# A change to a kernel

A Trainium2 kernel in raw Bass. Each change is traced through the code before it is run; then its result is given, and at the end why.

## The inputs

From the reference program:

~~~python
kernel_name = 'mk_vit_tower_d4_tok_img256_r4_e3ad93'
~~~

The reference program's inputs, by name, type and shape:

~~~text
x: float32 [4, 64, 64, 64]
L0_tok_norm_w: float32 [64]
L0_tok_norm_b: float32 [64]
L0_tok_fc_w: float32 [1, 64]
L0_tok_fc_b: float32 [1]
L0_attn_W_fx: float32 [512, 64]
L0_attn_b_fx: float32 [512]
L0_attn_W_x: float32 [512, 64]
L0_attn_b_x: float32 [512]
L0_attn_W_slice: float32 [64, 64]
L0_attn_b_slice: float32 [64]
L0_attn_temperature: float32 [1, 8, 1, 1]
L0_attn_hy_in_w: float32 [1168, 512]
L0_attn_hy_conv_w: float32 [640, 3]
L0_attn_hy_conv_b: float32 [640]
L0_attn_hy_dt_bias: float32 [8]
L0_attn_hy_A_log: float32 [8]
L0_attn_hy_D: float32 [8]
L0_attn_hy_fcD_w: float32 [8, 512]
L0_attn_hy_norm_w: float32 [512]
L0_attn_hy_out_w: float32 [512, 512]
L0_attn_out_w: float32 [64, 512]
L0_attn_out_b: float32 [64]
L0_ffn_Wr: float32 [64, 8]
L0_ffn_br: float32 [8]
L0_ffn_W1: float32 [8, 64, 128]
L0_ffn_b1: float32 [8, 128]
L0_ffn_W2: float32 [8, 128, 64]
L0_ffn_b2: float32 [8, 64]
L0_ffn_gamma: float32 [64]
L0_ffn_beta: float32 [64]
L1_attn_ln_w: float32 [2, 64]
L1_attn_ln_b: float32 [2, 64]
L1_attn_in_w: float32 [2, 256, 64]
L1_attn_out_w: float32 [2, 64, 128]
L1_attn_conv_w_f: float32 [2, 128, 4]
L1_attn_conv_b_f: float32 [2, 128]
L1_attn_xproj_w_f: float32 [2, 48, 128]
L1_attn_dt_w_f: float32 [2, 128, 16]
L1_attn_dt_b_f: float32 [2, 128]
L1_attn_A_log_f: float32 [2, 128, 16]
L1_attn_Dp_f: float32 [2, 128]
L1_attn_conv_w_r: float32 [2, 128, 4]
L1_attn_conv_b_r: float32 [2, 128]
L1_attn_xproj_w_r: float32 [2, 48, 128]
L1_attn_dt_w_r: float32 [2, 128, 16]
L1_attn_dt_b_r: float32 [2, 128]
L1_attn_A_log_r: float32 [2, 128, 16]
L1_attn_Dp_r: float32 [2, 128]
L1_attn_normf_w: float32 [64]
L1_attn_normf_b: float32 [64]
L1_ffn_attention_mask: float32 [8, 1, 1, 1024]
L1_ffn_wr: float32 [64, 1]
L1_ffn_br: float32 [1]
L1_ffn_w1: float32 [64, 256]
L1_ffn_b1: float32 [256]
L1_ffn_w2: float32 [256, 64]
L1_ffn_b2: float32 [64]
L2_attn_A: float32 [64]
L2_attn_Bv: float32 [64]
L2_attn_C: float32 [64, 48]
L2_attn_M: float32 [48, 8, 1]
L2_attn_M_phi_plus: float32 [24, 64, 64]
L2_attn_M_phi_minus: float32 [24, 64, 64]
L2_ffn_router_w1: float32 [64, 32]
L2_ffn_router_b1: float32 [32]
L2_ffn_router_w2: float32 [32, 6]
L2_ffn_router_b2: float32 [6]
L2_ffn_expert_w1: float32 [6, 64, 64]
L2_ffn_expert_b1: float32 [6, 64]
L2_ffn_expert_w2: float32 [6, 64, 64]
L2_ffn_expert_b2: float32 [6, 64]
L2_ffn_expert_w3: float32 [6, 64, 64]
L2_ffn_expert_b3: float32 [6, 64]
L3_attn_A_diag: float32 [64]
L3_attn_B: float32 [64, 64, 2]
L3_attn_C: float32 [64, 64, 2]
L3_attn_D: float32 [64]
L3_attn_dt: float32 [64]
L3_ffn_Wq_pk: float32 [64, 512]
L3_ffn_pk_keys: float32 [2, 64, 8, 32]
L3_ffn_Wq: float32 [64, 512]
L3_ffn_keys_table: float32 [32768, 64]
L3_ffn_values_table: float32 [32768, 64]
L3_ffn_Wo: float32 [512, 64]
~~~

## The kernel

This version passes the check below. Parts that the changes do not touch are left out, as marked.

~~~python
from contextlib import ExitStack
import numpy as np
import concourse.bass as bass
from concourse import mybir
ALU = mybir.AluOpType
ACT = mybir.ActivationFunctionType
F32 = mybir.dt.float32
I32 = mybir.dt.int32
U32 = mybir.dt.uint32
AX = mybir.AxisListType.X
P = 128
B, D, SEQ = 4, 64, 2048
TOK = B * SEQ
NT = TOK // P
TPB = SEQ // P
CH = 512
# ... lines 17 to 35 left out
    def sb(self, name, shape, dt=F32):
        return self.ctx.enter_context(self.nc.sbuf_tensor(f"{self.name}_{name}", list(shape), dt))
    def ps(self, name, shape, dt=F32):
        return self.ctx.enter_context(self.nc.psum_tensor(f"{self.name}_{name}", list(shape), dt))
    def sem(self, name, pool_dma=False):
        self.sems.append(self.ctx.enter_context(self.nc.semaphore(f"{self.name}_{name}")))
        if pool_dma:
            self.pool_sems.append(self.sems[-1])
        return self.sems[-1]
# ... lines 45 to 48 left out
def norm_turn(nc, name, h, hn, ident, hT=None, ln=None):
# ... lines 50 to 55 left out
        block = s.ctx.enter_context(nc.Block())
# ... lines 57 to 100 left out
            def _(pe):
                for c in range(NC):
                    pe.wait_ge(normed, c // (NC // B) + 1)
                    if c >= 2:
                        pe.wait_ge(copied, c - 1)
                    for a in range(4):
                        last = pe.transpose(turned[c % 2][:, a, :], hn[:, 4 * c + a, :], ident[:])
                    last.then_inc(turns, 1)
            if hT.shape[0] > D:
                @block.gpsimd
                def _(pool):
                    pool.memset(hT[D:D + 1, :], 1.0)
# ... lines 113 to 118 left out
SIDE = 64 * 64
NX = B * SIDE // P
XPB = SIDE // P
def select_top(nc, name, score, keep, k, ones, upper, rank=None):
    cols = score.shape[2]
    with Scope(nc, name) as s:
# ... lines 125 to 129 left out
        total = s.ps("total", [P, B])
        below, column = s.ps("below", [P, B, cols]), s.ps("column", [P, B, cols])
        counted, summed, marked, ranked = s.sem("counted"), s.sem("summed"), s.sem("marked"), s.sem("ranked")
        block = s.ctx.enter_context(nc.Block())
        n_counts, n_ranks = 33, 1 if rank is None else 2
        @block.tensor
        def _(pe):
            for i in range(n_counts):
                pe.wait_ge(counted, i + 1)
                pe.matmul(total[:], ones[:], count[:], start=True, stop=True).then_inc(summed, 1)
# ... lines 140 to 207 left out
            def _(dve):
                for b in range(B):
                    dve.tensor_scalar(place[:, b, :], rank[:, b, :], float(b * SEQ - 1 - 2 * TOK), None, ALU.add)
                dve.drain()
                dve.tensor_tensor(place[:], place[:], keep[:], ALU.mult)
                dve.drain()
                dve.tensor_scalar(row[:], place[:].rearrange("p b c -> p (b c)"), float(2 * TOK), None,
                                  ALU.add).then_inc(found, 1)
            @block.gpsimd
            def _(pool):
                pool.wait_ge(found, 1)
                for t in range(NX):
                    pool.indirect_dma_start(kept, bass.IndirectOffsetOnAxis(ap=row[:, t:t + 1], axis=0), xt[:, t, :],
                                            None, bounds_check=TOK - 1, oob_is_err=False).then_inc(moved, 16)
                pool.wait_ge(moved, 16 * NX)
            @block.sync
            def _(sp):
                sp.wait_ge(moved, 16 * NX)
                sp.dma_start(h[:], kept.rearrange("(t p) d -> p t d", p=P)).then_inc(loaded, 16)
                sp.wait_ge(loaded, 16)
def image_scores(nc, A, xt, score, ident):
    rows = A["l0_rows"]
    with Scope(nc, "l0i") as s:
        img, par = s.sb("img", [D, 2, SIDE]), s.sb("par", [P, 3 * D + 1])
# ... lines 232 to 238 left out
        block = s.ctx.enter_context(nc.Block())
        G = XPB // 8
        @block.sync
        def _(sp):
            sp.dma_start(par[:], rows.broadcast_to((P, 3 * D + 1))).then_inc(loaded, 16)
            for b in range(B):
                if b >= 2:
                    sp.wait_ge(turns, G * (b - 1))
                sp.dma_start(img[:, b % 2, :], A["l0_x"][b]).then_inc(imaged[b % 2], 16)
# ... lines 248 to 260 left out
        def _(act):
            for k in range(B * G):
                act.wait_ge(turns, k + 1)
                act.activation(xt[:, 8 * k:8 * k + 8, :], turned[k % 2][:], ACT.Copy).then_inc(copied, 1)
            act.wait_ge(ready, 1)
            act.activation(var[:], var[:], ACT.Sqrt).then_inc(rooted, 1)
# ... lines 267 to 296 left out
HD, GS, HI = 8, 64, 512
NSTATE, HK = 64, 3
CJ = HI // P
CIN = 2 * HI + 2 * NSTATE + 2 * HD
BL = B * GS
# ... lines 302 to 310 left out
def slice_weights(nc, A, h, ident, ones, swT, raw):
    with Scope(nc, "pw") as s0:
# ... lines 313 to 315 left out
        with Scope(nc, "pf") as s:
# ... lines 317 to 322 left out
            def _(sp):
                sp.dma_start(wx[:], A["p_wx"]).then_inc(loaded, 16)
                sp.dma_start(wsl[:], A["p_wslice"]).then_inc(loaded, 16)
                sp.dma_start(bsl[:], A["p_bslice"]).then_inc(loaded, 16)
                sp.dma_start(temp[:], A["p_temp"].broadcast_to((D + 1, HD))).then_inc(loaded, 16)
            @block.tensor
            def _(pe):
                pe.wait_ge(loaded, 64)
                for n in range(HD):
                    pe.matmul(F[:, n, :], wx[:, n, :], wsl[:], start=True, stop=True).then_inc(folded, 1)
# ... lines 333 to 344 left out
        with nc.Fori(0, B) as b:
            with Scope(nc, "pb") as u:
# ... lines 347 to 350 left out
                T = u.ps("T", [D, CH])
# ... lines 352 to 359 left out
                def _(pool):
                    pool.memset(haug[:, :, D:D + 1], 1.0)
                    pool.drain()
                    pool.memset(hTt[D:D + 1], 1.0).then_inc(copied, 1)
                    pool.drain()
                    pool.tensor_copy(haug[:, :, 0:D], hn_b[:, b]).then_inc(copied, 1)
# ... lines 366 to 445 left out
def mixer_inputs(nc, A, ident, raw, xcv, zs, dt_dram, dA_dram):
    with Scope(nc, "qi") as s0:
# ... lines 448 to 458 left out
            def _(sp):
                sp.dma_start(wfx[:], A["q_wfx"]).then_inc(loaded, 16)
# ... lines 461 to 482 left out
            def _(act):
                for b in range(B):
                    act.wait_ge(flipped, b + 1)
                    act.activation(rawT[:, b, :], R[0:D + 1, b, :], ACT.Copy).then_inc(copied, 1)
# ... lines 487 to 501 left out
        with Scope(nc, "qp") as s:
            inw = s.sb("inw", [P, CJ, CIN])
            cpar, dpar = s.sb("cpar", [P, CJ + 2, HK + 1]), s.sb("dpar", [2 * HD, 3])
            pad = s.sb("pad", [P, CJ + 2, B, GS + HK - 1])
            dt, e, q, r, dA = (s.sb(n, [2 * HD, BL]) for n in ("dt", "e", "q", "r", "dA"))
            X = s.ps("X", [P, CJ + 2, BL])
            Z = s.ps("Z", [GS, B, HI])
            T = s.ps("T", [2 * HD, BL])
            loaded, made, zeroed, copied, convd = (s.sem(n) for n in ("loaded", "made", "zeroed", "copied", "convd"))
            mag, softd, negd, stored = (s.sem(n) for n in ("mag", "softd", "negd", "stored"))
# ... lines 512 to 514 left out
            def _(sp):
                sp.dma_start(inw[:], A["q_inw"]).then_inc(loaded, 16)
# ... lines 517 to 519 left out
                sp.dma_start(dt_dram, dt[:]).then_inc(stored, 16)
                sp.wait_ge(mag, 5)
                sp.dma_start(dA_dram, dA[:]).then_inc(stored, 16)
                sp.wait_ge(stored, 32)
            @block.gpsimd
            def _(pool):
                pool.memset(pad[:], 0.0).then_inc(zeroed, 1)
            @block.tensor
            def _(pe):
                pe.wait_ge(loaded, 48)
                for k in range(CJ):
                    last = pe.matmul(T[:], inw[:, k, CIN - 2 * HD:CIN], uT[:, k, :], start=(k == 0), stop=(k == CJ - 1))
                last.then_inc(made, 1)
                for g, m in groups:
                    at = HI + (g * P if g <= CJ else HI + NSTATE)
                    for k in range(CJ):
                        last = pe.matmul(X[0:m, g, :], inw[:, k, at:at + m], uT[:, k, :], start=(k == 0),
                                         stop=(k == CJ - 1))
                last.then_inc(made, 1)
                for b in range(B):
                    for k in range(CJ):
                        last = pe.matmul(Z[:, b, :], uT[:, k, b * GS:(b + 1) * GS], inw[:, k, 0:HI], start=(k == 0),
# ... lines 542 to 544 left out
            def _(act):
# ... lines 546 to 557 left out
                act.activation(dA[:], dt[:], ACT.Exp, scale=dpar[:, 2:3]).then_inc(mag, 1)
                act.wait_ge(zeroed, 1)
                act.wait_ge(made, 2)
                for g, m in groups:
                    act.activation(pad[0:m, g, :, HK - 1:], X[0:m, g, :].rearrange("p (b l) -> p b l", b=B),
# ... lines 563 to 569 left out
            def _(dve):
# ... lines 571 to 586 left out
                for g, m in groups:
                    dve.wait_ge(copied, g + 1)
                    dve.tensor_scalar(xcv[0:m, g], pad[0:m, g, :, 0:GS], cpar[0:m, g, 0:1], None, ALU.mult)
                    for i in range(1, HK):
                        dve.drain()
                        last = dve.scalar_tensor_tensor(xcv[0:m, g], pad[0:m, g, :, i:i + GS], cpar[0:m, g, i:i + 1],
                                                        xcv[0:m, g], ALU.mult, ALU.add)
                    last.then_inc(convd, 1)
def mixer_scan(nc, A, ident, xcv, zs, dt_dram, dA_dram, ow):
    with Scope(nc, "qs") as s:
        dts = s.sb("dts", [GS, 2 * HD, B])
        dA = s.sb("dA", [GS, 2, 2 * HD, GS])
# ... lines 599 to 604 left out
        hyw, outw = s.sb("hyw", [P, CJ, HI]), s.sb("outw", [P, CJ, D])
# ... lines 606 to 609 left out
        params, decayed = s.sem("params"), [s.sem(f"decayed{i}") for i in range(2)]
# ... lines 611 to 613 left out
        block = s.ctx.enter_context(nc.Block())
        dA_b = dA_dram.rearrange("h (b l) -> b h l", b=B)
        @block.sync
        def _(sp):
            sp.dma_start(fcd[:], A["q_fcd"]).then_inc(params, 16)
            sp.dma_start(rows[:], A["q_rows"].broadcast_to((GS, HD + HI))).then_inc(params, 16)
            sp.dma_start(hyw[:], A["q_hyw"]).then_inc(params, 16)
            sp.dma_start(outw[:], A["q_outw"]).then_inc(params, 16)
            with nc.allow_non_contiguous_dma(reason="dt with slices on partitions: 4096 values"):
                sp.dma_start(dts[:], dt_dram.rearrange("h (b l) -> l h b", b=B)).then_inc(params, 16)
            for b in range(B):
                if b >= 2:
                    sp.wait_ge(mixed, b - 1)
                sp.dma_start(dA[:, b % 2], dA_b[b:b + 1].broadcast_to((GS, 2 * HD, GS))).then_inc(decayed[b % 2], 16)
        @block.tensor
        def _(pe):
# ... lines 630 to 658 left out
            for b in range(B):
                for n in range(HD):
                    j, lo = n // 2, n % 2 * D
                    last = pe.matmul(O1[lo:lo + D, j, b * GS:(b + 1) * GS], otT[lo:lo + D, j, b * GS:(b + 1) * GS],
                                     outw[lo:lo + D, j, :], start=True, stop=True)
            last.then_inc(last_out, 1)
        @block.scalar
        def _(act):
            for b in range(B):
                act.wait_ge(meaned, b + 1)
                act.activation(ms[:], ms[:], ACT.Sqrt).then_inc(rooted, 1)
                act.wait_ge(flipped, b + 1)
                act.activation(ygT[:, :, b * GS:(b + 1) * GS], G1[:], ACT.Copy).then_inc(copied, 1)
        @block.vector
        def _(dve):
            dve.tensor_copy(eye[:], bm(ident[0:GS, 0:GS], HD))
            dve.wait_ge(params, 80)
            for b in range(B):
                dve.wait_ge(decayed[b % 2], 16 * (b // 2 + 1))
                d = dA[:, b % 2]
# ... lines 679 to 728 left out
def read_back(nc, A, h, swT, ow):
    with Scope(nc, "pr") as s:
        ob = s.sb("ob", [P, D])
        Y = [s.ps(f"Y{i}", [P, 8, D]) for i in range(2)]
        loaded, made, added = s.sem("loaded"), s.sem("made"), s.sem("added")
        block = s.ctx.enter_context(nc.Block())
        @block.sync
        def _(sp):
            sp.dma_start(ob[:], A["p_ob"].broadcast_to((P, D))).then_inc(loaded, 16)
        @block.tensor
        def _(pe):
            for t in range(NT):
                g = t // 8
                if t % 8 == 0 and g >= 2:
                    pe.wait_ge(added, g - 1)
# ... lines 744 to 749 left out
        def _(dve):
            dve.wait_ge(loaded, 16)
            dve.tensor_tensor(h[:], h[:], bm(ob[:], NT), ALU.add)
            dve.drain()
            for g in range(NT // 8):
                dve.wait_ge(made, g + 1)
                dve.tensor_tensor(h[:, 8 * g:8 * g + 8, :], h[:, 8 * g:8 * g + 8, :], Y[g % 2][:],
                                  ALU.add).then_inc(added, 1)
E0, F0, K0 = 8, 128, 2
CAPACITY = float(-(-TOK * 5 // (4 * E0)))
def l0_ffn(nc, A, h, ident, ones, upper, dram):
    with Scope(nc, "l0f") as s0:
        hn, hT = s0.sb("hn", [P, NT, D]), s0.sb("hT", [D, TOK])
# ... lines 763 to 765 left out
        par = s0.sb("par", [P, 2 * D])
        norm_turn(nc, "l0fn", h, hn, ident, hT)
        route(nc, A, hT, ones, ident, chosen, rows1, rows2, par)
        hT_b = hT[:].rearrange("d (b n) -> d b n", b=B)
        hn_b = hn[:].rearrange("p (b t) d -> p b t d", b=B)
        out_b = out[:].rearrange("p (b t) d -> p b t d", b=B)
        with nc.Fori(0, B) as b:
            with Scope(nc, "l0b") as u:
# ... lines 774 to 779 left out
                T = [u.ps(f"T{i}", [P, 4, D]) for i in range(2)]
# ... lines 781 to 857 left out
        norm_turn(nc, "l0fm", out, hn, ident, None, (par[:, 0:D], par[:, D:2 * D]))
# ... lines 859 to 861 left out
            def _(dve):
                dve.tensor_tensor(h[:], h[:], hn[:], ALU.add)
def route(nc, A, hT, ones, ident, chosen, rows1, rows2, par):
    with Scope(nc, "l0r") as s:
        wr, br, sel = s.sb("wr", [D, E0]), s.sb("br", [B, E0]), s.sb("sel", [B, B, P])
# ... lines 867 to 874 left out
        block = s.ctx.enter_context(nc.Block())
        n_par = par.shape[1]
        @block.sync
        def _(sp):
            sp.dma_start(wr[:], A["l0f_wr"]).then_inc(loaded, 16)
            sp.dma_start(br[:], A["l0f_br"].broadcast_to((B, E0))).then_inc(loaded, 16)
            sp.dma_start(sel[:], A["l0f_sel"]).then_inc(loaded, 16)
            sp.dma_start(par[:], A["l0f_rows"].broadcast_to((P, n_par))).then_inc(loaded, 16)
            sp.wait_ge(loaded, 64)
        @block.gpsimd
        def _(pool):
            pool.iota(lane_i[:], [[1, 1]], base=0, channel_multiplier=1).then_inc(iotad, 1)
        @block.tensor
        def _(pe):
# ... lines 889 to 894 left out
            for b in range(B):
                last = pe.matmul(wide[:, b, :], sel[:, b, :], pick[:], start=True, stop=True)
            last.then_inc(made, 1)
        @block.scalar
        def _(act):
            for i in range(2):
                act.wait_ge(ready, i + 1)
                act.activation(p[:], p[:], ACT.Exp, accum_out=red[:, 1:2]).then_inc(expd, 1)
            act.wait_ge(ready, 3)
            act.activation(sh[:, 1:2], sh[:, 1:2], ACT.Exp).then_inc(expd, 1)
        @block.vector
        def _(dve):
# ... lines 907 to 915 left out
            dve.tensor_reduce(mean[:], hT[:].rearrange("d (b n) -> d b n", b=B), AX, ALU.add)
            dve.drain()
            dve.tensor_scalar(mean[:], mean[:], 1.0 / SEQ, None, ALU.mult).then_inc(meaned, 1)
# ... lines 919 to 923 left out
            dve.tensor_scalar(scale[:], load[:], float(SEQ) / CAPACITY, 1.0, ALU.mult, ALU.max)
# ... lines 925 to 946 left out
            for i, n in enumerate((D, F0)):
                dve.tensor_scalar(place[:, i], wide[:, :, 0:K0], float(n), lane[:], ALU.mult, ALU.add)
            dve.drain()
            dve.tensor_copy(rows1[:], place[:, 0])
            dve.tensor_copy(rows2[:], place[:, 1])
DI, DS, DR, DC, LAYERS = 2 * D, 16, 16, 4, 2
A_MAX = 82.0
BF16 = mybir.dt.bfloat16
BASE = 32
def l1_attn(nc, A, h, ident, dram):
    with Scope(nc, "l1a") as s0:
        hh = s0.sb("hh", [P, NT, D])
        rows = s0.sb("rows", [P, (2 * LAYERS + 2) * D])
        with Scope(nc, "l1p") as s:
            loaded = s.sem("loaded")
            block = s.ctx.enter_context(nc.Block())
            @block.sync
            def _(sp):
                sp.dma_start(rows[:], A["l1a_rows"].broadcast_to((P, rows.shape[1]))).then_inc(loaded, 16)
                sp.wait_ge(loaded, 16)
        def row(i):
            return rows[:, i * D:(i + 1) * D]
# ... lines 969 to 977 stand in the diff
            @block.vector
            def _(dve):
                dve.tensor_tensor(h[:], h[:], hh[:], ALU.add)
def make_selectors(nc, ident, sel):
    with Scope(nc, "l1s") as s:
        hot = s.sb("hot", [P, 2 * DS])
        block = s.ctx.enter_context(nc.Block())
        @block.vector
        def _(dve):
            dve.tensor_tensor(hot[:], ident[:, 32:64], ident[:, 64:96], ALU.add)
            dve.drain()
# ... lines 989 to 995 stand in the diff
        par, negA = s.sb("par", [DI, 2, PD]), s.sb("negA", [DI, 2, DS])
        xpw, dtw = s.sb("xpw", [DI, 2, P]), s.sb("dtw", [DR, 2, DI])
        with Scope(nc, f"m{layer}p") as u:
            loaded, capped, raised = u.sem("loaded"), u.sem("capped"), u.sem("raised")
            block = u.ctx.enter_context(nc.Block())
            @block.sync
            def _(sp):
                for dst, src in ((inw, "inw"), (outw, "outw"), (par, "par"), (xpw, "xpw"), (dtw, "dtw")):
                    sp.dma_start(dst[:], A["l1a_" + src][layer]).then_inc(loaded, 16)
            @block.vector
            def _(dve):
                dve.wait_ge(loaded, 80)
                dve.tensor_scalar(negA[:], par[:, :, DC + 3:DC + 3 + DS], A_MAX, None, ALU.min).then_inc(capped, 1)
                dve.wait_ge(raised, 1)
                dve.tensor_scalar(negA[:], negA[:], -1.0, None, ALU.mult)
            @block.scalar
            def _(act):
# ... lines 1013 to 1044 stand in the diff
            pool.memset(x[:, pad + SEQ:], 0.0).then_inc(zeroed, 1)
            for r in range(2):
                pool.wait_ge(rounded, 4 * r + 4)
                pool.tensor_tensor(listf[64:P, r], listf[64:P, r], split[64:P, r], ALU.subtract).then_inc(left, 1)
# ... lines 1049 to 1062 stand in the diff
            for c in range(4):
                for a in range(4):
                    last = pe.transpose(W[0:D, 1, c * CH + a * P:c * CH + (a + 1) * P], turn_me[:, 4 * c + a, :],
                                        ident[:])
                last.then_inc(flipped, 1)
            for c in range(4):
                pe.wait_ge(turned, c + 1)
                pe.matmul(W[:, 0, ch(c)], inw[:, 0:DI], hT[:, ch(c)], start=True, stop=True)
                pe.matmul(W[:, 1, ch(c)], inw[:, DI:2 * DI], hT[:, ch(c)], start=True, stop=True).then_inc(projected, 1)
            for r in range(2):
                for c in range(4):
                    pe.wait_ge(silud, 4 * r + c + 1)
                    pe.matmul(W[:, r, ch(c)], xpw[:, r, :], xc[:, r, ch(c)], start=True, stop=True).then_inc(listed, 1)
                for c in range(4):
                    pe.wait_ge(rounded, 4 * r + c + 1)
# ... lines 1078 to 1097 stand in the diff
                    last = pe.matmul(W[:, 0, t * D:(t + 1) * D], ysum[:, t * P:(t + 1) * P], outw[:],
                                     start=True, stop=True)
            last.then_inc(out, 1)
        @block.scalar
        def _(act):
            act.activation(turn_me, hh_b[:, b], ACT.Copy).then_inc(fetched, 1)
            for c in range(4):
                act.wait_ge(flipped, c + 1)
                act.activation(hT[:, ch(c)], W[0:D, 1, ch(c)], ACT.Copy).then_inc(turned, 1)
            act.wait_ge(zeroed, 1)
            for c in range(4):
                act.wait_ge(projected, c + 1)
                act.activation(x[:, pad + c * CH:pad + (c + 1) * CH], W[:, 0, ch(c)], ACT.Copy).then_inc(taken, 1)
            act.activation(gate[:], W[:, 1], ACT.Silu)
            for r in range(2):
                for c in range(4):
                    act.wait_ge(convd, 4 * r + c + 1)
                    act.activation(xc[:, r, ch(c)], work[r][:, ch(c)], ACT.Silu,
                                   bias=par[:, r, DC:DC + 1]).then_inc(silud, 1)
                for c in range(4):
                    act.wait_ge(listed, 4 * r + c + 1)
                    act.activation(listf[:, r, ch(c)], W[:, r, ch(c)], ACT.Copy)
                    act.activation(split[:, r, ch(c)], W[:, r, ch(c)], ACT.Copy).then_inc(rounded, 1)
                for c in range(4):
                    act.wait_ge(dtraw, 4 * r + c + 1)
                    act.activation(dt[:, r, ch(c)], W[:, r, ch(c)], ACT.Identity, bias=par[:, r, DC + 1:DC + 2])
                    act.activation(dtx[:, r, ch(c)], W[:, r, ch(c)], ACT.Abs,
                                   bias=par[:, r, DC + 1:DC + 2]).then_inc(mag, 1)
                act.drain()
                for c in range(4):
                    act.activation(dtx[:, r, ch(c)], dtx[:, r, ch(c)], ACT.Exp, scale=-1.0)
                act.drain()
                for c in range(4):
                    act.activation(dA[:, r, ch(c)], dtx[:, r, ch(c)], ACT.Ln, bias=1.0).then_inc(logd, 1)
                act.wait_ge(left, r + 1)
                act.activation(split[64:P, r], listf[64:P, r], ACT.Copy).then_inc(rounded2, 1)
            act.wait_ge(dtd, 8)
# ... lines 1135 to 1141 stand in the diff
                                   scale=par[:, k, DC + 2:DC + 3]).then_inc(direct, 1)
        @block.vector
        def _(dve):
            def conv(r):
                for c in range(4):
                    dve.wait_ge(taken, c + 1 if r == 0 else 4)
                    for i in range(DC):
                        at = (i if r == 0 else 2 * pad - i) + c * CH
                        if i == 0:
                            dve.tensor_scalar(work[r][:, ch(c)], x[:, at:at + CH], par[:, r, 0:1], None, ALU.mult)
                        else:
                            dve.drain()
                            last = dve.scalar_tensor_tensor(work[r][:, ch(c)], x[:, at:at + CH], par[:, r, i:i + 1],
                                                            work[r][:, ch(c)], ALU.mult, ALU.add)
                    last.then_inc(convd, 1)
            conv(0)
            conv(1)
            for r in range(2):
                for c in range(4):
                    w = work[r][:, ch(c)]
                    dve.wait_ge(logd, 4 * r + c + 1)
                    dve.tensor_scalar(w, dtx[:, r, ch(c)], 1.0, -1.0, ALU.add, ALU.add)
                    dve.drain()
                    dve.tensor_tensor(w, dtx[:, r, ch(c)], w, ALU.subtract)
                    dve.drain()
                    dve.tensor_tensor(w, w, dA[:, r, ch(c)], ALU.add)
                    dve.drain()
                    dve.scalar_tensor_tensor(dt[:, r, ch(c)], dt[:, r, ch(c)], 0.0, w, ALU.max, ALU.add).then_inc(dtd, 1)
                    dve.drain()
# ... lines 1171 to 1193 stand in the diff
HID1 = 4 * D
def l1_ffn(nc, A, h, ident, ones, upper, dram):
    keep_n = SEQ // 2 - 1
    with Scope(nc, "l1f") as s0:
        hn, hT = s0.sb("hn", [P, NT, D]), s0.sb("hT", [D, TOK])
        weight, keep = s0.sb("weight", [P, B, TPB]), s0.sb("keep", [P, B, TPB])
        par = s0.sb("par", [P, 2 * D + 1])
        norm_turn(nc, "l1fn", h, hn, ident, hT)
        with Scope(nc, "l1w") as s:
            prod = s.sb("prod", [P, TPB, D])
            loaded = s.sem("loaded")
            block = s.ctx.enter_context(nc.Block())
            @block.sync
            def _(sp):
                sp.dma_start(par[:], A["l1f_rows"].broadcast_to((P, 2 * D + 1))).then_inc(loaded, 16)
            @block.vector
            def _(dve):
                dve.wait_ge(loaded, 16)
                for b in range(B):
                    dve.tensor_tensor(prod[:], hn[:, b * TPB:(b + 1) * TPB, :], bm(par[:, 0:D], TPB), ALU.mult)
                    dve.drain()
                    dve.tensor_reduce(weight[:, b, :], prod[:], AX, ALU.add)
                    dve.drain()
                dve.tensor_scalar(weight[:], weight[:], par[:, 2 * D:2 * D + 1], None, ALU.add)
# ... lines 1218 to 1220 left out
        hT_b = hT[:].rearrange("d (b n) -> d b n", b=B)
        with nc.Fori(0, B) as b:
            with Scope(nc, "l1b") as u:
# ... lines 1224 to 1232 left out
                def _(sp):
                    sp.dma_start(w1[:], A["l1f_w1"]).then_inc(loaded, 16)
                    sp.dma_start(w2[:], A["l1f_w2"]).then_inc(loaded, 16)
                    sp.dma_start(b1[:], A["l1f_b1"]).then_inc(loaded, 16)
# ... lines 1237 to 1256 left out
                def _(act):
                    for k in range(8):
                        act.wait_ge(made, k + 1)
                        if k >= 4:
                            act.wait_ge(done, k // 2 - 1)
                        act.activation(hid[:, k // 2 % 2, k % 2, :], X2[k % 2][:], ACT.Gelu_apprx_tanh,
                                       bias=b1[:, k % 2:k % 2 + 1]).then_inc(active, 1)
                @block.vector
                def _(dve):
                    dve.tensor_tensor(wk[:], weight[:, b], keep[:, b], ALU.mult)
                    dve.wait_ge(done, 4)
                    dve.tensor_tensor(y[:], Y[:], bm(par[:, D:2 * D], TPB), ALU.add)
# ... lines 1269 to 1275 left out
HS = ST // 2
TP = TAPS // 2 + 1
FIL = HS + 2 * TP
GE = 12
HALF = SEQ // 2
def l2_attn(nc, A, h, ident, dram):
    with Scope(nc, "l2a") as s0:
        hn, hT = s0.sb("hn", [P, NT, D]), s0.sb("hT", [D, TOK])
        mixer = s0.sb("mixer", [P, HS + TP, 2, D])
        decay = s0.sb("decay", [P, HS])
        norm_turn(nc, "l2an", h, hn, ident, hT)
        with Scope(nc, "l2m") as s:
            phi, cb, bv = s.sb("phi", [SK, D, D]), s.sb("cb", [SK, 2, FIL]), s.sb("bv", [SK, 2, HS])
            csum = s.sb("csum", [SK, 2])
            W = s.ps("W", [P, -(-D // GE), CH])
# ... lines 1291 to 1293 left out
            def _(sp):
                sp.dma_start(phi[:], A["l2a_phi"]).then_inc(loaded, 16)
                sp.dma_start(cb[:], A["l2a_cm"]).then_inc(loaded, 16)
                sp.dma_start(bv[:].rearrange("k a s -> k (a s)"), A["l2a_bv"].broadcast_to((SK, ST))).then_inc(loaded, 16)
                sp.dma_start(decay[:], A["l2a_decay"]).then_inc(loaded, 16)
                sp.wait_ge(loaded, 64)
            @block.tensor
            def _(pe):
                pe.wait_ge(scaled, 1)
                for e in range(D):
                    for half in range(2):
                        last = pe.matmul(W[half * D:(half + 1) * D, e // GE, e % GE * FIL:(e % GE + 1) * FIL],
                                         phi[:, :, e], cb[:, half, :], start=True, stop=True)
                last.then_inc(made, 1)
            @block.vector
            def _(dve):
# ... lines 1310 to 1316 left out
                first = HS + TP
                dve.tensor_tensor(cb[:, 0, first:first + 1], cb[:, 0, first:first + 1], csum[:, 0:1],
                                  ALU.add).then_inc(scaled, 1)
                dve.wait_ge(made, 1)
                for g in range(-(-D // GE)):
                    n = min(GE, D - g * GE)
                    seen = W[:, g, 0:n * FIL].rearrange("p (e f) -> p f e", f=FIL)
# ... lines 1324 to 1327 left out
        hT_b = hT[:].rearrange("d (b n) -> d b n", b=B)
        h_b = h[:].rearrange("p (b t) d -> p b t d", b=B)
        with nc.Fori(0, B) as b:
            with Scope(nc, "l2r") as u:
                x = u.sb("x", [P, SEQ])
                late = u.sb("late", [P, TAPS + SEQ])
                state = u.sb("state", [P, 2, SEQ])
                yT = u.sb("yT", [D, SEQ])
                Y = u.ps("Y", [P, HALF])
                T = u.ps("T", [P, TPB, D])
# ... lines 1338 to 1341 left out
                def _(sp):
                    sp.dma_start(x[0:D, :], hT_b[:, b, :]).then_inc(loaded, 16)
                    sp.dma_start(x[D:P, :], hT_b[:, b, :]).then_inc(loaded, 16)
                    sp.wait_ge(zeroed, 1)
                    sp.dma_start(late[0:D, TAPS:TAPS + SEQ], hT_b[:, b, :]).then_inc(loaded, 16)
                    sp.dma_start(late[D:P, TAPS + 1:TAPS + SEQ], hT_b[:, b, 0:SEQ - 1]).then_inc(loaded, 16)
                @block.gpsimd
                def _(pool):
                    pool.memset(late[:, 0:TAPS + 1], 0.0).then_inc(zeroed, 1)
                @block.vector
                def _(dve):
                    dve.wait_ge(loaded, 64)
                    for j in range(HS):
                        if j >= 2:
                            dve.wait_ge(used, j - 1)
                        dve.tensor_tensor_scan(state[:, j % 2, :], decay[:, j:j + 1].broadcast_to((P, SEQ)), x[:], 0.0,
# ... lines 1358 to 1361 left out
                def _(act):
                    act.wait_ge(used, HS)
                    for i in range(2):
                        for parity in range(2):
                            last = act.activation(yT[:, i * HALF + parity:(i + 1) * HALF:2],
                                                  Y[parity * D:(parity + 1) * D, i * CH:(i + 1) * CH], ACT.Copy)
                        last.then_inc(woven, 1)
                @block.tensor
                def _(pe):
                    pe.wait_ge(loaded, 64)
                    for q in range(TP):
                        for c in range(2):
                            at = TAPS + 1 - 2 * q + c * SEQ // 2
# ... lines 1375 to 1389 left out
def l2_ffn(nc, A, h, ident, dram):
    with Scope(nc, "l2f") as s0:
        hn, hT = s0.sb("hn", [P, NT, D]), s0.sb("hT", [D, TOK])
        norm_turn(nc, "l2n", h, hn, ident, hT)
        h_b = h[:].rearrange("p (b t) d -> p b t d", b=B)
        hT_b = hT[:].rearrange("d (b n) -> d b n", b=B)
        with nc.Fori(0, B) as b:
            with Scope(nc, "l2b") as u:
# ... lines 1398 to 1402 left out
                hT_c, rh = u.sb("hT_c", [D, SEQ]), u.sb("rh", [RH, SEQ])
# ... lines 1404 to 1409 left out
                y, ysum = u.sb("y", [P, 2, E2, D]), u.sb("ysum", [P, TPB, D])
# ... lines 1411 to 1420 left out
                def _(sp):
                    for dst, src in ((rw1, "rw1"), (rw2, "rw2"), (rb1, "rb1"), (w1, "w1"), (w2, "w2"), (w3, "w3"),
                                     (b12, "b12")):
                        sp.dma_start(dst[:], A["l2f_" + src]).then_inc(loaded, 16)
                    sp.dma_start(rows[:], A["l2f_rows"].broadcast_to((P, NR))).then_inc(loaded, 16)
                @block.gpsimd
                def _(pool):
                    pool.iota(iota_i[:], [[0, TPB], [1, 8]], base=0, channel_multiplier=0).then_inc(iotad, 1)
                @block.tensor
                def _(pe):
# ... lines 1431 to 1441 left out
                    for c in range(4):
                        for layer in range(2):
                            for q in range(3):
                                if n >= 2:
                                    pe.wait_ge(active, n - 1)
                                if layer == 1:
                                    pe.wait_ge(active, 6 * c + q + 1)
                                pe.matmul(X2[n % 2][:], w1[:, q, :] if layer == 0 else w2[:, q, :],
                                          hT_c[:, c * CH:(c + 1) * CH] if layer == 0 else a1[:, q, :],
# ... lines 1451 to 1462 left out
                def _(act):
# ... lines 1464 to 1472 left out
                    for n in range(24):
                        c, layer, q = n // 6, n // 3 % 2, n % 3
                        act.wait_ge(made, n + 1)
                        if layer == 1 and c >= 2:
                            act.wait_ge(out, 4 * (c - 1))
                        act.activation(a1[:, q, :] if layer == 0 else a2[:, c % 2, q, :], X2[n % 2][:], ACT.Relu,
                                       bias=b12[:, layer, q:q + 1]).then_inc(active, 1)
                @block.vector
                def _(dve):
# ... lines 1482 to 1524 left out
                    for t in range(TPB):
# ... lines 1526 to 1531 left out
                        dve.tensor_reduce(ysum[:, t, :], y[:, v].rearrange("p e d -> p d e"), AX, ALU.add)
                    dve.drain()
                    dve.tensor_tensor(h_b[:, b], h_b[:, b], ysum[:], ALU.add)
STEP = 32
BLK = SEQ // STEP
def l3_attn(nc, A, h, ident, dram):
    with Scope(nc, "l3x") as s0:
        hn, hT = s0.sb("hn", [P, NT, D]), s0.sb("hT", [D, TOK])
        norm_turn(nc, "l3xn", h, hn, ident, hT)
        with Scope(nc, "l3y") as s:
# ... lines 1542 to 1554 left out
            DTS, NDA, IS, DS = (k[:, i:i + 1] for i in range(4))
            @block.sync
            def _(sp):
                sp.dma_start(bT[:], A["l3x_b"]).then_inc(loaded, 16)
                sp.dma_start(cT[:], A["l3x_c"]).then_inc(loaded, 16)
                sp.dma_start(osc[:], A["l3x_osc"]).then_inc(loaded, 16)
                sp.dma_start(drow[:], A["l3x_d"].broadcast_to((P, D))).then_inc(loaded, 16)
            @block.tensor
            def _(pe):
                pe.wait_ge(loaded, 64)
                for c in range(NC):
                    if c >= 2:
                        pe.wait_ge(driven, c - 1)
                    pe.matmul(X[c % 2][:], bT[:], hT[:, c * CH:(c + 1) * CH], start=True, stop=True).then_inc(made, 1)
# ... lines 1569 to 1576 left out
            def _(act):
                act.wait_ge(loaded, 64)
                act.activation(DTS, osc[:, 1:2], ACT.Sigmoid).then_inc(gate, 1)
                act.wait_ge(gate, 1)
                for c in range(NC):
                    act.wait_ge(made, c + 1)
                    act.activation(u[:, c * CH:(c + 1) * CH], X[c % 2][:], ACT.Copy, scale=DTS).then_inc(driven, 1)
            @block.vector
            def _(dve):
# ... lines 1586 to 1602 left out
                tt(DS, DTS, IS, ALU.mult)
# ... lines 1604 to 1607 left out
                dve.tensor_copy(mat[:, 2:3], DS)
# ... lines 1609 to 1620 left out
                drive = u[:].rearrange("p (c t) -> p t c", t=STEP)
# ... lines 1622 to 1624 left out
                def steps(store):
                    for t in range(STEP):
# ... lines 1627 to 1629 left out
                        stt(ynew, g[:], DS, yprev)
                        if t + 1 < STEP:
                            last = stt(z[:], g[:], IS, drive[:, t + 1], drain=False)
# ... lines 1633 to 1637 left out
                dve.tensor_copy(z[:], drive[:, 0])
# ... lines 1639 to 1658 left out
                dve.tensor_copy(z[:], drive[:, 0])
# ... lines 1660 to 1671 left out
HEADS, KEYS, TOPK, KV = 8, 64, 16, 2 * D
G2 = 2 * HEADS
GOT = 3
GROUP = 4
def l3_ffn(nc, A, h, ident, dram):
    with Scope(nc, "l3f") as s0:
        hT = s0.sb("hT", [D, TOK])
        with Scope(nc, "l3g") as s:
            hn = s.sb("hn", [P, NT, D])
            norm_turn(nc, "l3n", h, hn, ident, hT)
        with Scope(nc, "l3k") as s:
# ... lines 1683 to 1687 left out
            shared = (nc, A["l3_table"], h, hT, ident, wsim, iota, wq_all, wo_all, first_row, mask, kv)
# ... lines 1689 to 1701 left out
        block = w.ctx.enter_context(nc.Block())
        @block.sync
        def _(sp):
            sp.dma_start(wq[:], A["l3_wq_pk"]).then_inc(loaded, 16)
            sp.dma_start(keys[:], A["l3_pk_keys"]).then_inc(loaded, 16)
            sp.dma_start(wq_all[:], A["l3_wq"]).then_inc(loaded, 16)
            sp.dma_start(wo_all[D:KV], A["l3_wo"]).then_inc(loaded, 16)
        @block.tensor
        def _(pe):
            pe.wait_ge(loaded, 64)
            for g in range(G2):
                pe.matmul(fold[g // 8][:, g % 8, :], wq[:, g, :], keys[:, g, :],
                          start=True, stop=True).then_inc(folded, 1)
# ... lines 1715 to 1725 left out
        def _(dve):
            dve.wait_ge(folded, G2)
            for i in range(2):
                dve.tensor_copy(wsim[:, i * CH:(i + 1) * CH], fold[i][:].rearrange("d g k -> d (g k)"))
            dve.wait_ge(counted, 1)
            dve.tensor_copy(iota[:].rearrange("p a b -> p (a b)"), iota_i[:])
            dve.tensor_copy(first_row[:], rows_i[:])
def step(nc, table, h, hT, ident, wsim, iota, wq_all, wo_all, first_row, mask, kv, name, look, last_mix):
# ... lines 1734 to 1745 left out
    with Scope(nc, name) as u:
        if look:
# ... lines 1748 to 1754 left out
            final, pos = u.sb("final", [P, GOT, TOPK]), u.sb("pos", [P, TOPK], U32)
            part, partf = u.sb("part", [P, 2, TOPK], U32), u.sb("partf", [P, 2, TOPK])
            hit, side = u.sb("hit", [P, 2, TOPK, TOPK]), u.sb("side", [P, 2, TOPK])
            rowf, row = u.sb("rowf", [P, TOPK]), u.sb("row", [P, units, TOPK], U32)
            low, total = u.sb("low", [P, GOT]), u.sb("total", [P, GOT])
# ... lines 1760 to 1775 left out
        block = u.ctx.enter_context(nc.Block())
# ... lines 1777 to 1790 left out
        def _(pe):
# ... lines 1792 to 1826 left out
            def scores(m, i):
                if TPB * m + i >= 1:
                    pe.wait_ge(expd, TPB * m + i)
                for c in range(i // 4 + 1):
                    hi = min((i + 1) * P, (c + 1) * CH)
# ... lines 1832 to 1875 left out
        def _(act):
            def weigh(k):
                v = k % GOT
                act.wait_ge(picked, k + 1)
                act.activation(weight[:, v, :], final[:, v, :], ACT.Exp, bias=low[:, v:v + 1],
                               accum_out=total[:, v:v + 1]).then_inc(weighed, 1)
# ... lines 1882 to 1887 left out
            def fetch_made(m, b, n):
# ... lines 1889 to 1899 left out
                for half in range(2):
                    act.wait_ge(made, old + half + 9)
# ... lines 1902 to 2035 left out
        block = s.ctx.enter_context(nc.Block())
# ... lines 2037 to 2048 left out
def store_stream(nc, h, out):
    with Scope(nc, "store") as s:
        stored = s.sem("stored")
        block = s.ctx.enter_context(nc.Block())
        @block.sync
        def _(sp):
            sp.dma_start(out.rearrange("(t p) d -> p t d", p=P), h[:]).then_inc(stored, 16)
            sp.wait_ge(stored, 16)
def tower(nc, A, out):
    def dram(name, shape):
        return nc.dram_tensor(name, list(shape), F32, kind="Internal").ap()
    with Scope(nc, "tower") as s:
        h, ident = s.sb("h", [P, NT, D]), s.sb("ident", [P, P])
# ... lines 2062 to 2096 left out
def prep_l0f(i):
    sel=np.zeros((4,4,128),np.float32)
# ... lines 2099 to 2116 left out
def prep_l1a(i):
    g=lambda k:i['L1_attn_'+k]
    rows=np.concatenate([g('ln_w')[0],g('ln_b')[0],g('ln_w')[1],g('ln_b')[1],g('normf_w'),g('normf_b')])[None]
    par=np.stack([np.concatenate([g('conv_w_'+r),g('conv_b_'+r)[:,:,None],g('dt_b_'+r)[:,:,None],g('Dp_'+r)[:,:,None],g('A_log_'+r)],2) for r in 'fr'],2)
# ... lines 2121 to 2126 left out
def prep_l0a(i):
# ... lines 2128 to 2133 left out
    inw=g('hy_in_w').T.reshape(4,128,1168).transpose(1,0,2)
# ... lines 2135 to 2145 left out
    arrays, A = {}, {}
# ... lines 2147 to 2155 left out
~~~

## The check

Each version is built for the chip and then run in the instruction-level simulator with its race detector on. The run must end, and the outputs must be finite and agree with the reference within bounds. A version can fail by a data race, a semaphore race, a deadlock, NaN or inf, wrong values, a read of memory that it has not written, or a refusal by the build. The simulator fills memory that was never written with NaN and refuses most reads of bytes that still belong to an earlier tile.

## Change 1, to the kernel above

~~~diff
--- before.py
+++ after.py
@@ -969,9 +969,10 @@
         norm_turn(nc, "l1a0", h, hh, ident)
         sel = s0.sb("sel", [P, 2 * DS, DI], BF16)
         make_selectors(nc, ident, sel)
+        c_dram = dram("l1a_c", (2, DS, SEQ))
         for layer in range(LAYERS):
             norm_turn(nc, f"l1n{layer}", hh, hh, ident, None, (row(2 * layer), row(2 * layer + 1)))
-            mamba_layer(nc, A, layer, hh, ident, sel)
+            mamba_layer(nc, A, layer, hh, ident, sel, c_dram)
         norm_turn(nc, "l1a1", hh, hh, ident, None, (row(2 * LAYERS), row(2 * LAYERS + 1)))
         with Scope(nc, "l1q") as s:
             block = s.ctx.enter_context(nc.Block())
@@ -989,7 +990,7 @@
             dve.tensor_tensor(hot[:], hot[:], ident[:, 96:128], ALU.add)
             dve.drain()
             dve.tensor_copy(sel[:], bc(hot[:], DI))
-def mamba_layer(nc, A, layer, hh, ident, sel):
+def mamba_layer(nc, A, layer, hh, ident, sel, c_dram):
     PD = DC + 1 + 1 + 1 + DS
     with Scope(nc, f"m{layer}w") as s:
         inw, outw = s.sb("inw", [D, 2 * DI]), s.sb("outw", [DI, D])
@@ -1013,32 +1014,54 @@
                 act.wait_ge(capped, 1)
                 act.activation(negA[:], negA[:], ACT.Exp).then_inc(raised, 1)
         with nc.Fori(0, B) as b:
-            mamba_batch(nc, layer, b, hh, ident, sel, inw, outw, par, negA, xpw, dtw)
-def mamba_batch(nc, layer, b, hh, ident, sel, inw, outw, par, negA, xpw, dtw):
+            mamba_batch(nc, layer, b, hh, ident, sel, inw, outw, par, negA, xpw, dtw, c_dram)
+HALF_SEQ, CRING = SEQ // 2, 2
+PE_COLS = 1280
+PE_PARTS = ([(0, CH), (2 * CH, PE_COLS)], [(CH, 2 * CH)])
+def mamba_batch(nc, layer, b, hh, ident, sel, inw, outw, par, negA, xpw, dtw, c_dram):
     hh_b = hh[:].rearrange("p (b t) d -> p b t d", b=B)
     pad = DC - 1
     with Scope(nc, f"m{layer}") as u:
-        hT, x = u.sb("hT", [D, SEQ]), u.sb("x", [DI, SEQ + 2 * pad])
+        x = u.sb("x", [DI, SEQ + 2 * pad])
         gate, ysum = u.sb("gate", [DI, SEQ]), u.sb("ysum", [DI, SEQ])
         xc, split = u.sb("xc", [DI, 2, SEQ]), u.sb("split", [P, 2, SEQ], BF16)
         dt, dtx = u.sb("dt", [DI, 2, SEQ]), u.sb("dtx", [DI, 2, SEQ])
-        dA, st = u.sb("dA", [DI, 2, SEQ]), u.sb("st", [DI, SEQ])
-        drive, mul = u.sb("drive", [DI, SEQ]), u.sb("mul", [DI, 2, SEQ])
+        dA, st = u.sb("dA", [DI, 2, SEQ]), u.sb("st", [DI, 2, SEQ])
+        mul, wide_c = u.sb("mul", [DI, 2, SEQ]), u.sb("wide_c", [DI, CRING, SEQ])
         W = u.ps("W", [P, 2, SEQ])
         listf = mul
-        work = [drive, ysum]
-        turn_me = drive[:, 0:TPB * D].rearrange("p (t d) -> p t d", d=D)
+        hT = st[0:D, 1]
+        work = [st[:, 0], ysum]
+        turn_me = st[:, 0, 0:TPB * D].rearrange("p (t d) -> p t d", d=D)
         fetched = u.sem("fetched")
         zeroed, flipped, turned = u.sem("zeroed"), u.sem("flipped"), u.sem("turned")
         projected, taken, convd, silud = u.sem("projected"), u.sem("taken"), u.sem("convd"), u.sem("silud")
         listed, rounded, left, rounded2 = u.sem("listed"), u.sem("rounded"), u.sem("left"), u.sem("rounded2")
         settled, dtraw, mag, logd = u.sem("settled"), u.sem("dtraw"), u.sem("mag"), u.sem("logd")
         dtd, direct, decayed = u.sem("dtd"), u.sem("direct"), u.sem("decayed")
-        wideB, usedB, wideC, usedC = u.sem("wideB"), u.sem("usedB"), u.sem("wideC"), u.sem("usedC")
-        scanned, added, gated, out = u.sem("scanned"), u.sem("added"), u.sem("gated"), u.sem("out")
+        wideB, swept, multiplied, totalled = u.sem("wideB"), u.sem("swept"), u.sem("multiplied"), u.sem("totalled")
+        added, gated, out = u.sem("added"), u.sem("gated"), u.sem("out")
+        stored, c_in = [u.sem(f"stored{i}") for i in range(2)], [u.sem(f"c_in{i}") for i in range(CRING)]
         block = u.ctx.enter_context(nc.Block())
         def ch(c):
             return slice(c * CH, (c + 1) * CH)
+        def halves(k):
+            return (0, 1) if k < DS else (1, 0)
+        def half(hf, k=0):
+            lo, hi = hf * HALF_SEQ, (hf + 1) * HALF_SEQ
+            return slice(lo, hi) if k < DS else slice(hi - 1, lo - 1 if lo else None, -1)
+        @block.sync
+        def _(sp):
+            for r in range(2):
+                sp.wait_ge(rounded, 4 * r + 4)
+                sp.dma_start(c_dram[r], listf[DR + 2 * DS:DR + 3 * DS, r]).then_inc(stored[r], 16)
+            for k in range(2 * DS):
+                r, n = k // DS, k % DS
+                if n == 0:
+                    sp.wait_ge(stored[r], 16)
+                if k >= CRING:
+                    sp.wait_ge(multiplied, k - CRING + 1)
+                sp.dma_start(wide_c[:, k % CRING], c_dram[r, n:n + 1, :].broadcast_to((P, SEQ))).then_inc(c_in[k % CRING], 16)
         @block.gpsimd
         def _(pool):
             pool.memset(x[:, 0:pad], 0.0)
@@ -1049,14 +1072,19 @@
                 pool.wait_ge(rounded2, r + 1)
                 pool.tensor_tensor(split[96:P, r], listf[96:P, r], split[96:P, r], ALU.subtract).then_inc(settled, 1)
                 pool.drain()
-            pool.wait_ge(direct, 1)
+            pool.wait_ge(direct, 2)
+            pool.tensor_tensor(ysum[:], ysum[:], x[:, 0:SEQ], ALU.add)
+            pool.wait_ge(stored[1], 16)
             for k in range(2 * DS):
-                pool.wait_ge(usedC, k + 1)
+                pool.wait_ge(swept, 2 * k + 2)
+                pool.wait_ge(c_in[k % CRING], 16 * (k // CRING + 1))
+                if k >= 2:
+                    pool.wait_ge(totalled, k - 1)
                 pool.drain()
-                pool.tensor_tensor(ysum[:], ysum[:], mul[:, k % 2], ALU.add).then_inc(added, 1)
-            pool.drain()
-            pool.wait_ge(direct, 2)
-            pool.tensor_tensor(ysum[:], ysum[:], x[:, 0:SEQ], ALU.add).then_inc(added, 1)
+                pool.tensor_tensor(mul[:, k % 2], st[:, k % 2], wide_c[:, k % CRING], ALU.mult).then_inc(multiplied, 1)
+                pool.drain()
+                pool.tensor_tensor(ysum[:, PE_COLS:], ysum[:, PE_COLS:], mul[:, k % 2, PE_COLS:],
+                                   ALU.add).then_inc(added, 1)
         @block.tensor
         def _(pe):
             pe.wait_ge(fetched, 1)
@@ -1078,20 +1106,29 @@
                     pe.matmul(W[:, r, ch(c)], dtw[:, r, :], listf[0:DR, r, ch(c)],
                               start=True, stop=True).then_inc(dtraw, 1)
             pe.wait_ge(mag, 8)
+            def total(k, part):
+                if part == 0:
+                    pe.wait_ge(multiplied, k + 1)
+                for lo, hi in PE_PARTS[part]:
+                    last = pe.matmul(W[:, 1, lo:hi], ident[:], mul[:, k % 2, lo:hi],
+                                     start=(k == 0), stop=(k == 2 * DS - 1))
+                if part == 1:
+                    last.then_inc(totalled, 1)
             for k in range(2 * DS):
                 r, n = k // DS, k % DS
                 if n == 0:
                     pe.wait_ge(settled, r + 1)
-                if k >= 1:
-                    pe.wait_ge(usedB, k)
-                for c in range(4):
-                    last = pe.matmul(W[:, 0, ch(c)], sel[:, n, :], split[:, r, ch(c)], start=True, stop=True)
-                last.then_inc(wideB, 1)
-                if k >= 1:
-                    pe.wait_ge(usedC, k)
-                for c in range(4):
-                    last = pe.matmul(W[:, 1, ch(c)], sel[:, DS + n, :], split[:, r, ch(c)], start=True, stop=True)
-                last.then_inc(wideC, 1)
+                for pos, hf in enumerate(halves(k)):
+                    if k >= 1:
+                        pe.wait_ge(swept, 2 * (k - 1) + halves(k - 1).index(hf) + 1)
+                    for c in (2 * hf, 2 * hf + 1):
+                        last = pe.matmul(W[:, 0, ch(c)], sel[:, n, :], split[:, r, ch(c)], start=True, stop=True)
+                    last.then_inc(wideB, 1)
+                    if k >= 2:
+                        total(k - 2, pos)
+            for k in (2 * DS - 2, 2 * DS - 1):
+                total(k, 0)
+                total(k, 1)
             for c in range(4):
                 pe.wait_ge(gated, c + 1)
                 for t in range(4 * c, 4 * c + 4):
@@ -1135,7 +1172,7 @@
             for k in range(2 * DS):
                 r, n = k // DS, k % DS
                 if k >= 2:
-                    act.wait_ge(scanned, k - 1)
+                    act.wait_ge(swept, 2 * k - 2)
                 act.activation(dA[:, k % 2], dt[:, r], ACT.Exp, scale=negA[:, r, n:n + 1]).then_inc(decayed, 1)
                 if k < 2:
                     act.activation(ysum[:] if k == 0 else x[:, 0:SEQ], xc[:, k], ACT.Copy,
@@ -1171,23 +1208,28 @@
                     dve.tensor_tensor(dtx[:, r, ch(c)], dt[:, r, ch(c)], xc[:, r, ch(c)], ALU.mult)
             dve.drain()
             for k in range(2 * DS):
-                r, n = k // DS, k % DS
-                way = slice(None, None, 1 if r == 0 else -1)
-                dve.wait_ge(wideB, k + 1)
-                dve.tensor_tensor(drive[:], dtx[:, r], W[:, 0], ALU.mult).then_inc(usedB, 1)
-                dve.drain()
-                dve.wait_ge(decayed, k + 1)
-                dve.tensor_tensor_scan(st[:, way], dA[:, k % 2, way], drive[:, way], 0.0,
-                                       ALU.mult, ALU.add).then_inc(scanned, 1)
-                dve.wait_ge(wideC, k + 1)
-                if k >= 2:
-                    dve.wait_ge(added, k - 1)
-                elif k == 1:
-                    dve.wait_ge(settled, 2)
-                dve.drain()
-                dve.tensor_tensor(mul[:, k % 2], st[:], W[:, 1], ALU.mult).then_inc(usedC, 1)
-            dve.wait_ge(added, 2 * DS + 1)
+                r = k // DS
+                for pos, hf in enumerate(halves(k)):
+                    dve.wait_ge(wideB, 2 * k + pos + 1)
+                    dve.tensor_tensor(W[:, 0, half(hf)], dtx[:, r, half(hf)], W[:, 0, half(hf)], ALU.mult)
+                    dve.drain()
+                    if pos == 0:
+                        dve.wait_ge(decayed, k + 1)
+                        if k >= 2:
+                            dve.wait_ge(multiplied, k - 1)
+                        first = 0.0
+                    else:
+                        edge = HALF_SEQ - 1 if r == 0 else HALF_SEQ
+                        first = st[:, k % 2, edge:edge + 1]
+                    dve.tensor_tensor_scan(st[:, k % 2, half(hf, k)], dA[:, k % 2, half(hf, k)], W[:, 0, half(hf, k)],
+                                           first, ALU.mult, ALU.add).then_inc(swept, 1)
+            dve.wait_ge(totalled, 2 * DS)
+            dve.wait_ge(added, 2 * DS)
             for c in range(4):
+                lo, hi = c * CH, min((c + 1) * CH, PE_COLS)
+                if lo < hi:
+                    dve.tensor_tensor(ysum[:, lo:hi], ysum[:, lo:hi], W[:, 1, lo:hi], ALU.add)
+                    dve.drain()
                 dve.tensor_tensor(ysum[:, ch(c)], ysum[:, ch(c)], gate[:, ch(c)], ALU.mult).then_inc(gated, 1)
             dve.wait_ge(out, 1)
             dve.tensor_copy(hh_b[:, b], W[:, 0, 0:TPB * D].rearrange("p (t d) -> p t d", d=D))
~~~

### Trace

Step 1. The diff in order.
- `l1_attn`: adds the DRAM tensor `l1a_c` of (2, 16, 2048) and hands it down to `mamba_layer` and `mamba_batch`.
- Constants: `HALF_SEQ` 1024, `CRING` 2, `PE_COLS` 1280, and `PE_PARTS` for columns of `W[:, 1]`.
- Buffers: `drive` and the separate `hT` go; `st` becomes two slots, `wide_c` is new. `hT` aliases `st[0:D, 1]`, `work[0]` and `turn_me` alias `st[:, 0]`.
- Semaphores: `usedB`, `wideC`, `usedC`, `scanned` go; `swept`, `multiplied`, `totalled`, `stored[2]`, `c_in[2]` come.
- SP: stores the C rows to DRAM and loads them back broadcast.
- Pool: multiplies by C, and sums only columns 1280 and up.
- PE: broadcasts B by half, and sums columns below 1280 in `W[:, 1]`.
- ACT: waits on `swept` for the `dA` slot.
- DVE: drive in place in PSUM, scan in two halves, final add of `W[:, 1]`.

Step 2. Which rows hold C? `hot` adds `ident[:, 32:64]`, `[:, 64:96]`, `[:, 96:128]`, so selector column n names rows 32+n, 64+n, 96+n. The old C used column `DS + n`, so row 48+n and its two copies. `listf[DR + 2 * DS:DR + 3 * DS, r]` is rows 48 to 63, the unsplit C. Pool's subtractions touch `listf[64:P]` only, so those rows stay whole. SP waits `rounded` 4r+4, and ACT's `listf` copy precedes the incrementing `split` copy on a strict FIFO queue.

Step 3. DRAM round trip. SP waits `stored[0]` 16 at k=0 and `stored[1]` 16 at k=16 before the first read of each plane. Each semaphore counts one DMA, so 16 means the whole store landed; the Trainium skill's DMA page says only the full 16 does.

For `c_in[k % 2]`: load 2 waits `multiplied` 1, and multiply 0 waited `c_in[0]` 16. Load 31 waits `multiplied` 30, hence multiply 29 and `c_in[1]` at 16·15. At most one load per semaphore is in flight, and no slot is overwritten before its multiply. Pool waits for all 32, so nothing remains at the block's end.

Step 4. `mul` is also `listf`. Could multiply 0 overwrite rows still being stored? Pool waits `stored[1]` 16 explicitly. For slot 0, `c_in[0]` 16 comes from a load issued after SP's `stored[0]` wait. PE's read of `listf[0:DR]` precedes `dtraw`, `mag`, `dtd` and then `swept`. ACT's read of `listf[64:P]` precedes `rounded2`, which Pool waited for. All readers are past.

Step 5. `st` aliases. `turn_me` is read by PE transposes; `conv(0)` writes `work[0]` after `taken` 1, which follows `projected` 1, issued by PE after all the transposes. `hT` in `st[0:D, 1]` is written by ACT, and read by PE until `projected` 4; conv(1) uses `ysum`, not this slot. The first overwrite is scan 1, after `wideB` 3, far behind on PE. `work[0]` uses by DVE end before the drain ahead of the loop; ACT's Silu reads precede `logd`. The aliases hold.

Step 6. W[:, 0] and its banks. Half 0 is banks 0-1, half 1 banks 2-3.
- k=1, pos 0: PE waits `swept` 1, scan 0 of half 0.
- k=16: `halves` is (1, 0); pos 0 waits 30+1+1 = 32 (half 1 of k=15, swept second); pos 1 waits 31, half 0.
- k=31: waits 61 for half 1 and 62 for half 0.

So PE rewrites a half only after its scan. DVE waits `wideB` 2k+pos+1 before touching it. When PE writes one half, DVE is in the other, in other banks. k=0 follows `mag` 8, so ACT has left PSUM.

Step 7. DVE operands. `tensor_tensor(W, dtx, W)` has one PSUM input and an fp32 output; the scan has `dA` in SBUF and W in PSUM. The limit of one PSUM tensor input is kept. A drain parts the multiply from the scan.

The reversed slices: hf=1 gives slice(2047, 1023, -1), 1024 elements; hf=0 gives slice(1023, None, -1), also 1024. The carry is column 1023 forward and 1024 backward, each the last element of the first scan. Is it landed? The drain after the second half's multiply stands between the two scans, so yes.

Step 8. `st` and `dA` slots. Scan 2 waits `multiplied` 1; scan 31 waits 30, multiply 29. ACT's k=2 waits `swept` 2, k=31 waits 60: both scans of k-2. Pool's multiply k waits `swept` 2k+2, both halves.

Step 9. Accumulation in `W[:, 1]`. Columns 0-512 are bank 4, 512-1024 bank 5, 1024-1280 bank 6. Each bank has one group: start at k=0, stop at k=31, so no clear hits another group. Both parts of k precede k+1. `totalled` comes after part 1, and PE's matmuls complete in order, so part 0 is covered. Pool's multiply k waits `totalled` k-1, that is total(k-2); its own add of that slot is ahead of a drain. The operands are fp32 identity and fp32 `mul`; the sum is a plain one.

Step 10. Is there a cycle? At k=2 PE issues half 0, then total(0, 0) waits `multiplied` 1, which needs `swept` 2 and load 0. Scan 2 needs `multiplied` 1 too. Multiply 2 needs `swept` 6 and `totalled` 1; PE issues total(0, 1) after the second half of k=2, which waits only `swept` 4. Multiply 3 needs `totalled` 2, issued in k=3. The tail totals 30 and 31 need `multiplied` 31 and 32, neither waiting on later PE work. Every wait looks backwards.

Step 11. `ysum`. ACT writes it with `direct` 1 and `x` with `direct` 2; Pool adds after 2, then drains before the loop. Pool adds columns 1280 up 32 times. DVE waits `totalled` 32 and `added` 32. It adds columns 0-512, 512-1024 and 1024-1280, draining before the gate; c=3 has lo 1536 and hi 1280, skipped. Each column is summed once. PE's output matmuls go to banks 0-1, away from banks 4-6.

Step 12. Space: the batch scope is 147,480 bytes per partition. The printed outer tiles add about 46.6 KB, giving roughly 194 KB against about 212,800. Lines of `tower` left out may hold small constants; growth is 8 KiB. Between batches `c_dram` is rewritten, but its last read was waited on by Pool, in an earlier block.

Step 13. Nothing found stands. The riskiest new access is the second scan of each k, seeded from `st[:, k % 2, edge:edge + 1]`, closed by the `dve.drain()` before it; next is Pool's overwrite of `listf`, closed by `pool.wait_ge(stored[1], 16)` and the `c_in` wait. What remains is builder support for an AP seed and a bounded negative slice. The forecast is a pass.

Verdict before the run: it passes the check (chance of passing: 85 in 100).

### Result

The version passed the check. It also gave the right result on a Trainium2 chip.

## Why change 1 passed

A near version failed with a semaphore race:

~~~text
SemaphoreRace: SP (I-4181) waits for semaphore $242 m0_stored >= 16, which can be met by SP (I-4177) (incremented it to 16) and also by SP (I-4179) (incremented it to 32): on hardware the wait may pass after either.
~~~

From that version to this one:

~~~diff
--- before.py
+++ after.py
@@ -1042,5 +1042,5 @@
         wideB, swept, multiplied, totalled = u.sem("wideB"), u.sem("swept"), u.sem("multiplied"), u.sem("totalled")
         added, gated, out = u.sem("added"), u.sem("gated"), u.sem("out")
-        stored, c_in = u.sem("stored"), [u.sem(f"c_in{i}") for i in range(CRING)]
+        stored, c_in = [u.sem(f"stored{i}") for i in range(2)], [u.sem(f"c_in{i}") for i in range(CRING)]
         block = u.ctx.enter_context(nc.Block())
         def ch(c):
@@ -1055,9 +1055,9 @@
             for r in range(2):
                 sp.wait_ge(rounded, 4 * r + 4)
-                sp.dma_start(c_dram[r], listf[DR + 2 * DS:DR + 3 * DS, r]).then_inc(stored, 16)
+                sp.dma_start(c_dram[r], listf[DR + 2 * DS:DR + 3 * DS, r]).then_inc(stored[r], 16)
             for k in range(2 * DS):
                 r, n = k // DS, k % DS
                 if n == 0:
-                    sp.wait_ge(stored, 16 * (r + 1))
+                    sp.wait_ge(stored[r], 16)
                 if k >= CRING:
                     sp.wait_ge(multiplied, k - CRING + 1)
@@ -1075,5 +1075,5 @@
             pool.wait_ge(direct, 2)
             pool.tensor_tensor(ysum[:], ysum[:], x[:, 0:SEQ], ALU.add)
-            pool.wait_ge(stored, 32)
+            pool.wait_ge(stored[1], 16)
             for k in range(2 * DS):
                 pool.wait_ge(swept, 2 * k + 2)
~~~

The place that could most easily have broken is SP's reuse of the DRAM rows. Both stores, `c_dram[0]` and `c_dram[1]`, are issued before the k loop, so both can be in flight when SP waits at k=0.

In the near version both incremented one `stored`. The message reports SP (I-4181) waiting for `m0_stored >= 16`, which I-4177 (to 16) or I-4179 (to 32) can meet. The only wait on `stored` for 16 is `sp.wait_ge(stored, 16 * (r + 1))` at r=0, and SP's two stores are the only instructions that increment it. Passing it therefore did not prove that plane 0 had landed before the broadcast load read it.

The rule comes from the message, and the Trainium skill's DMA page agrees. Increments from two DMAs in flight mix on one semaphore, since a DMA's engines finish independently; a wait that means only one of them needs a semaphore that the other does not increment.

Here `.then_inc(stored[r], 16)` with `sp.wait_ge(stored[r], 16)` leaves one store behind each wait. Pool's `stored, 32` became `stored[1], 16`. Plane 0's store is then covered for Pool through `c_in[0]`, whose first load SP issues after its `stored[0]` wait. `c_in` is also split by slot, and load k waits `multiplied` k-1, so one load per semaphore is pending.

The trace in hindsight. Step 3 decided it: "Each semaphore counts one DMA" is the property the near version lacked, and step 4 carried it to the `listf` overwrite. One detail of step 11 is false: Pool does not drain before the loop; the first `pool.drain()` after the `ysum` and `x` add stands inside the loop, ahead of multiply 0, and it still precedes Pool's first add into `ysum`. Recounts agree: load 31 waits `multiplied` 30 and follows `c_in[1]` at 240; k=16 waits `swept` 32 then 31; k=31 waits 61 then 62; the batch scope is 147,480 bytes and the printed outer tiles 46,648. Step 12 rested partly on left-out lines of `tower`. Step 13 left open the builder's support for a tensor slice as the scan's seed and for the bounded negative slice; the build and simulator pass settle that, and the correct result on the chip shows both working there.

To carry over. When a change issues several DMAs before waiting on the first, check that no two in flight increment the semaphore of a wait that means only one of them. Then check that a wait moved to one of the split semaphores still covers the other DMA by some path.
